# A change to a kernel

A Trainium2 kernel in raw Bass. Each change is traced through the code before it is run; then its result is given, and at the end why.

## The inputs

From the reference program:

~~~python
kernel_name = 'mk_macaron_d1_jaxref_r8_5804a2'
~~~

The reference program's inputs, by name, type and shape:

~~~text
L0_attn_x: float32 [16, 256, 128]
L0_attn_Wq: float32 [128, 128]
L0_attn_bq: float32 [128]
L0_attn_Wk: float32 [128, 32]
L0_attn_bk: float32 [32]
L0_attn_Wv: float32 [128, 32]
L0_attn_bv: float32 [32]
L0_attn_Wc: float32 [32, 64]
L0_attn_We: float32 [64, 32]
L0_attn_Wo: float32 [128, 128]
L0_attn_bo: float32 [128]
L0_attn_gamma: float32 [128]
L0_attn_beta: float32 [128]
L0_ffn_W_gate_router: float32 [128, 8]
L0_ffn_expert_bias: float32 [8]
L0_ffn_Wg: float32 [8, 128, 96]
L0_ffn_Wu: float32 [8, 128, 96]
L0_ffn_Wd: float32 [8, 96, 128]
L0_ffn_Wg_s: float32 [128, 96]
L0_ffn_Wu_s: float32 [128, 96]
L0_ffn_Wd_s: float32 [96, 128]
~~~

## The kernel

This version passes the check below. Parts that the changes do not touch are left out, as marked.

~~~python
from contextlib import ExitStack
import concourse.bass as bass
from concourse import mybir
ALU = mybir.AluOpType
ACT = mybir.ActivationFunctionType
F32 = mybir.dt.float32
F32R = mybir.dt.float32r
U32 = mybir.dt.uint32
AX_X = mybir.AxisListType.X
P = 128
LN_EPS = 1e-5
DEN_EPS = 1e-6
ROUTE_EPS = 1e-20
TILES = 4
CHUNK = TILES * P
STEPS = 7
Y_TABLE = [
    ["in_stat", "in_norm", "ffn_hidden", "out_down", "out_copy", "end_div", "end_oT", "end_o_hi", "end_o_lo"],
    ["ffn_hidden", "end_proj", "out_T", "end_res", "out_add", "end_norm"],
    ["att_stat", "ffn_hidden", "in_yT", "in_hi", "in_lo", "x_copy", "att_norm", "end_x2"],
    ["in_route", "in_exp", "in_sel:0", "ffn_hidden", "in_sel:1", "att_yT", "att_hi", "att_lo", "in_sel:2"],
    ["in_sel:3", "ffn_hidden", "in_sel:4", "att_qkv:0", "att_qkv:1", "att_exp:0", "att_exp:1", "att_feat:0",
     "in_sel:5", "att_feat:1", "in_sel:6"],
    ["in_sel:7", "ffn_hidden", "in_sel:8", "att_kv:0", "att_kv:1", "att_kv:2", "att_kv:3"],
    ["in_sel:9", "ffn_hidden", "in_sel:10", "in_sel:11", "in_sel:12", "in_sel:13", "in_wT", "in_wT_copy"],
]
X_TABLE = [
    ["in_stat", "ffn_hidden", "out_down", "out_copy", "in_norm", "att_cum:0", "att_cum_copy:0", "att_mul:0"],
    ["ffn_hidden", "out_T", "out_add", "att_cum:1", "att_cum_copy:1", "att_mul:1"],
    ["ffn_hidden", "att_red:0", "in_yT", "in_hi", "in_lo", "x2_copy", "out_store", "att_cum:2", "att_cum_copy:2",
     "att_mul:2"],
    ["in_route", "in_exp", "att_red:1", "ffn_hidden", "in_sel:0", "att_cum:3", "att_cum_copy:3", "att_mul:3"],
    ["in_sel:1", "ffn_hidden", "in_sel:2", "att_red:2", "in_sel:3"],
    ["in_sel:4", "ffn_hidden", "in_sel:5", "in_sel:6", "att_red:3", "in_sel:7", "att_beta"],
    ["in_sel:8", "ffn_hidden", "in_sel:9", "in_sel:10", "in_sel:11", "in_sel:12", "in_sel:13", "in_wT",
     "in_wT_copy"],
]
def broadcast_free(ap, axis, n):
    names = [f"a{i}" for i in range(len(ap.shape))]
    new = names[:axis] + ["z"] + names[axis:]
    if axis < len(names):
        joined = names[:axis] + [f"(z {names[axis]})"] + names[axis + 1:]
    else:
        joined = names[:-1] + [f"({names[-1]} z)"]
    shape = list(ap.shape)
    shape.insert(axis, n)
    return ap.rearrange(f"{' '.join(joined)} -> {' '.join(new)}", z=1).to_broadcast(shape)
def macaron_kernel(nc, x, Wq, bq, Wk, bk, Wv, bv, Wc, We, Wo, bo, gamma, beta,
                   Wr, expert_bias, Wg, Wu, Wd, Wg_s, Wu_s, Wd_s, out):
    B, S, D = x.shape
    KV = Wk.shape[1]
    L = Wc.shape[1]
    E, _, FE = Wg.shape
    FS = Wg_s.shape[1]
    FR = E * FE
    HD = 8
    G = KV // HD
    H = D // HD
    R = H // G
    QKV = D + 2 * KV
    V1 = HD + 1
    KVC = G * HD * V1
    NCH = B * S // CHUNK
    assert D == P and FR % P == 0 and FR // P + 1 == STEPS and S == 2 * P and NCH >= 4
    x_dram = x.rearrange("b s d -> (b s) d").rearrange("(c i p) d -> c p i d", i=TILES, p=P)
    out_dram = out.rearrange("b s d -> (b s) d").rearrange("(c i p) d -> c p i d", i=TILES, p=P)
    with ExitStack() as ctx:
        def sb(name, shape, dt=F32):
            return ctx.enter_context(nc.sbuf_tensor(name, shape, dt))
        def sem(name):
            return ctx.enter_context(nc.semaphore(name))
        wg_raw, wu_raw = sb("wg_raw", [P, FR + FS]), sb("wu_raw", [P, FR + FS])
        wd = sb("wd", [P, STEPS, D])
        wr_raw = sb("wr_raw", [P, E])
        wqkv_raw = sb("wqkv_raw", [P, QKV])
# ... lines 76 to 80 left out
        gamma_b, beta_b, ebias_b = sb("gamma_b", [P, D]), sb("beta_b", [P, D]), sb("ebias_b", [P, E])
        wg_hi, wg_lo = sb("wg_hi", [P, FR + FS], F32R), sb("wg_lo", [P, FR + FS], F32R)
        wu_hi, wu_lo = sb("wu_hi", [P, FR + FS], F32R), sb("wu_lo", [P, FR + FS], F32R)
        wr_hi, wr_lo = sb("wr_hi", [P, E], F32R), sb("wr_lo", [P, E], F32R)
# ... lines 85 to 90 left out
        spread_raw, spread = sb("spread_raw", [2 * E, FR]), sb("spread", [2 * E, FR], F32R)
# ... lines 92 to 101 left out
        fyT_hi = [sb(f"fyT_hi{i}", [P, CHUNK], F32R) for i in range(2)]
        fyT_lo = [sb(f"fyT_lo{i}", [P, CHUNK], F32R) for i in range(2)]
        exp_neg, denom, score, biased = (sb(n, [P, TILES, E]) for n in ("exp_neg", "denom", "score", "biased"))
        top_val, top_idx = sb("top_val", [P, TILES, 8]), sb("top_idx", [P, TILES, 8], U32)
# ... lines 106 to 110 left out
        route_parts = sb("route_parts", [P, TILES, 2 * E], F32R)
        wT = [sb(f"wT{i}", [2 * E, CHUNK], F32R) for i in range(2)]
        silu_g = [sb(f"silu_g{i}", [P, CHUNK]) for i in range(2)]
        gated = [sb(f"gated{i}", [P, CHUNK]) for i in range(2)]
        hidden = sb("hidden", [P, STEPS, CHUNK])
        downT = sb("downT", [P, CHUNK])
        ayT_hi, ayT_lo = sb("ayT_hi", [P, CHUNK], F32R), sb("ayT_lo", [P, CHUNK], F32R)
# ... lines 118 to 128 left out
        def bank(name):
            return ctx.enter_context(nc.psum_tensor(name, [P, 512], F32))
        ps_gate, ps_up = [bank("ps_gate0"), bank("ps_gate1")], [bank("ps_up0"), bank("ps_up1")]
        ps_w, ps_down, ps_f, ps_a = bank("ps_w"), bank("ps_down"), bank("ps_f"), bank("ps_a")
        w_loaded, small_loaded = sem("w_loaded"), sem("small_loaded")
        x_loaded, x_copied, x2_copied = sem("x_loaded"), sem("x_copied"), sem("x2_copied")
        zeroed, masks_made, consts_made = sem("zeroed"), sem("masks_made"), sem("consts_made")
        dve_consts = sem("dve_consts")
        fold_ready, fold_copied = sem("fold_ready"), sem("fold_copied")
        hi_made, weights_split = sem("hi_made"), sem("weights_split")
        stats_made = {k: sem(f"stats_made_{k}") for k in "FAZ"}
        moments_made = {k: sem(f"moments_made_{k}") for k in "FAZ"}
        eps_added = {k: sem(f"eps_added_{k}") for k in "FAZ"}
        rstd_made = {k: sem(f"rstd_made_{k}") for k in "FAZ"}
        norm_made = {k: sem(f"norm_made_{k}") for k in "FAZ"}
        fyT_ready, fyT_hi_made, fyT_lo_made = sem("fyT_ready"), sem("fyT_hi_made"), sem("fyT_lo_made")
        logits_ready, exp_made, sel_chain, w_made = (
            sem("logits_ready"), sem("exp_made"), sem("sel_chain"), sem("w_made"))
        wT_ready, wT_copied = sem("wT_ready"), sem("wT_copied")
        gate_ready, up_ready, silu_made, gated_made, hidden_made = (
            sem("gate_ready"), sem("up_ready"), sem("silu_made"), sem("gated_made"), sem("hidden_made"))
        down_ready, down_copied, out_ready, out_added = (
            sem("down_ready"), sem("down_copied"), sem("out_ready"), sem("out_added"))
        ayT_ready, ayT_hi_made, ayT_lo_made = sem("ayT_ready"), sem("ayT_hi_made"), sem("ayT_lo_made")
        qkv_ready, qkv_read, feat_made = sem("qkv_ready"), sem("qkv_read"), sem("feat_made")
        kv_made, cum_ready, cum_copied, prod_made, red_made = (
            sem("kv_made"), sem("cum_ready"), sem("cum_copied"), sem("prod_made"), sem("red_made"))
        den_chain, o_made = sem("den_chain"), sem("o_made")
        oT_ready, oT_hi_made, oT_lo_made = sem("oT_ready"), sem("oT_hi_made"), sem("oT_lo_made")
        z_ready, z_added, z_scaled, x2_made, beta_added = (
            sem("z_ready"), sem("z_added"), sem("z_scaled"), sem("x2_made"), sem("beta_added"))
        out_stored = sem("out_stored")
        waits_passed = sem("waits_passed")
        SEL_CHAIN = 14
        def slot1(c):
            return c if isinstance(c, int) and c < 2 else 2 * c - 2
        def slot2(c):
            return c + NCH if isinstance(c, int) and c >= NCH - 2 else 2 * c + 3
        def need(eng, semaphore, value):
            if not isinstance(value, int) or value > 0:
                eng.wait_ge(semaphore, value)
        def need_apart(eng, semaphore, value):
            if not isinstance(value, int) or value > 0:
                eng.wait_ge(semaphore, value).then_inc(waits_passed, 1)
        def walk(eng, do):
            def entry(name, args):
                name, *number = name.split(":")
                if name in do:
                    do[name](*args, *map(int, number))
            def ffn_args(which, c):
                slot = slot1(c) if which == 1 else slot2(c)
                return slot, slot % 2 if isinstance(slot, int) else which - 1, which, c
            def run(ffn, table, args):
                for m in range(STEPS):
                    if ffn is not None:
                        slot, copy, _, _ = ffn
                        entry("ffn_step", (slot, copy, m, (copy + m) % 2))
                    for name in table[m]:
                        kind = name.split("_")[0]
                        if kind == "ffn" and ffn is not None:
                            entry(name, (slot, copy, m, (copy + m) % 2))
                        elif kind in args:
                            entry(name, args[kind])
            def exists(c):
                return not isinstance(c, int) or 0 <= c < NCH
            def y_args(n):
                args = {}
                if exists(n):
                    args |= {"out": ffn_args(1, n), "att": (n,)}
                if exists(n - 1):
                    args["end"] = (n - 1,)
                if exists(n + 1):
                    args |= {"in": ffn_args(1, n + 1), "x": (n + 1,)}
                return args
            def x_args(n):
                args = {}
                if exists(n - 3):
                    args["out"] = ffn_args(2, n - 3)
                if exists(n - 1):
                    args["att"] = (n - 1,)
                if exists(n - 2):
                    args |= {"in": ffn_args(2, n - 2), "x2": (n - 2,)}
                return args
            def slot_y(n):
                run(ffn_args(2, n - 2) if exists(n - 2) else None, Y_TABLE, y_args(n))
            def slot_x(n):
                run(ffn_args(1, n) if exists(n) else None, X_TABLE, x_args(n))
            entry("x_copy", (0,))
            run(None, Y_TABLE, {"in": ffn_args(1, 0)})
            run(ffn_args(1, 0), Y_TABLE, {"in": ffn_args(1, 1)})
            run(ffn_args(1, 1), Y_TABLE, {"out": ffn_args(1, 0), "att": (0,), "x": (1,)})
            run(None, X_TABLE, {"att": (0,), "in": ffn_args(1, 2)})
            run(ffn_args(1, 2), Y_TABLE, {"out": ffn_args(1, 1), "end": (0,), "att": (1,), "x": (2,)})
            run(None, X_TABLE, x_args(2))
            slot_y(2)
            slot_x(3)
            with eng.Fori(3, NCH - 1) as n:
                slot_y(n)
                slot_x(n + 1)
            slot_y(NCH - 1)
            for n in range(NCH, NCH + 2):
                slot_x(n)
                slot_y(n)
            slot_x(NCH + 2)
        block = ctx.enter_context(nc.Block())
        @block.sync
        def _(sp):
            sp.dma_start(x_next[:], x_dram[0]).then_inc(x_loaded, 16)
            for dst, src in ((wr_raw[:], Wr), (wkv_in[:, 0:KV], Wk), (wkv_in[:, KV:2 * KV], Wv), (wc_in[:], Wc),
                             (we_in[:], We), (bkv_col[:, 0:1], bk.rearrange("(p a) -> p a", a=1)),
                             (bkv_col[:, 1:2], bv.rearrange("(p a) -> p a", a=1)),
                             (wqkv_raw[:, 0:D], Wq), (wo_raw[:], Wo),
                             (bias_raw[:, 0:D], bq.rearrange("(a d) -> a d", a=1)),
                             (bias_raw[:, QKV:QKV + D], bo.rearrange("(a d) -> a d", a=1)),
                             (gamma_b[:], gamma.rearrange("(a d) -> a d", a=1).to_broadcast([P, D])),
                             (beta_b[:], beta.rearrange("(a d) -> a d", a=1).to_broadcast([P, D])),
                             (ebias_b[:], expert_bias.rearrange("(a d) -> a d", a=1).to_broadcast([P, E]))):
                sp.dma_start(dst, src).then_inc(small_loaded, 16)
            sp.dma_start(wd[:, 0:STEPS - 1, :],
                         Wd.rearrange("e f d -> (e f) d").rearrange("(m p) d -> p m d", p=P)).then_inc(w_loaded, 16)
            sp.dma_start(wd[0:FS, STEPS - 1, :], Wd_s).then_inc(w_loaded, 16)
            def x_load(c):
                need_apart(sp, x_copied, c)
                need_apart(sp, norm_made["F"], slot1(c - 1) + 1)
                sp.dma_start(x_next[:], x_dram[c]).then_inc(x_loaded, 16)
            x_load(1)
            x_load(2)
            with sp.Fori(3, NCH) as c:
                x_load(c)
            sp.wait_ge(out_stored, 16 * NCH)
        @block.gpsimd
        def _(pool):
            pool.memset(ident[:], 0.0)
# ... lines 262 to 274 left out
            def normalise(k, slot, source, free):
# ... lines 276 to 286 left out
                last.then_inc(norm_made[k], 1)
            def in_norm(slot, copy, which, c):
                def free():
                    need(pool, fyT_ready, slot)
                normalise("F", slot, x_next if which == 1 else x2, free)
            def att_norm(c):
                def free():
                    need(pool, z_added, c)
                normalise("A", c, x1, free)
            def att_beta(c):
                need(pool, x2_made, c)
                need(pool, out_added, slot1(c) + 1)
                pool.tensor_tensor(x1_beta[:], x1[:], broadcast_free(beta_b[:], 1, TILES), ALU.add
                                   ).then_inc(beta_added, 1)
            def end_norm(c):
                def free():
                    need(pool, z_scaled, c)
                normalise("Z", c, att_z, free)
            def att_kv(c, i):
                need(pool, feat_made, 2 * c + i // 2 + 1)
                if i == 0:
                    need(pool, cum_ready, TILES * c)
                key = qk_feat[:, i, D:D + KV].rearrange("p (g f) -> p g f", g=G)
                pool.tensor_tensor(kv[:, i, :].rearrange("p (g f v) -> p g f v", g=G, f=HD),
                                   broadcast_free(key, 3, V1), broadcast_free(v_ones[:, i], 2, HD), ALU.mult
                                   ).then_inc(kv_made, 1)
            def att_mul(c, i):
                need(pool, cum_copied, TILES * c + i + 1)
                need(pool, red_made, TILES * c + i - 1)
                for g in range(G):
                    qf = qk_feat[:, i, g * R * HD:(g + 1) * R * HD].rearrange("p (r f) -> p r f", r=R)
                    cum = kv_cum[:, i % 2, g * HD * V1:(g + 1) * HD * V1].rearrange("p (f v) -> p f v", f=HD)
                    dst = prod[:, i % 2, g * R * HD * V1:(g + 1) * R * HD * V1]
                    last = pool.tensor_tensor(dst.rearrange("p (r f v) -> p r f v", r=R, f=HD),
                                              broadcast_free(qf, 3, V1), broadcast_free(cum, 1, R), ALU.mult)
                last.then_inc(prod_made, 1)
            walk(pool, {"in_norm": in_norm, "att_norm": att_norm, "end_norm": end_norm, "att_beta": att_beta,
                        "att_kv": att_kv, "att_mul": att_mul})
        @block.scalar
        def _(act):
            act.dma_start(wg_raw[:, 0:FR].rearrange("p (e f) -> p e f", e=E), Wg.rearrange("e d f -> d e f")
                          ).then_inc(w_loaded, 16)
            act.dma_start(wu_raw[:, 0:FR].rearrange("p (e f) -> p e f", e=E), Wu.rearrange("e d f -> d e f")
                          ).then_inc(w_loaded, 16)
            act.dma_start(wg_raw[:, FR:FR + FS], Wg_s).then_inc(w_loaded, 16)
            act.dma_start(wu_raw[:, FR:FR + FS], Wu_s).then_inc(w_loaded, 16)
            act.wait_ge(small_loaded, 16 * 14)
            act.copy(wr_hi[:], wr_raw[:]).then_inc(hi_made, 1)
            act.wait_ge(w_loaded, 16 * 6)
            act.copy(wg_hi[:], wg_raw[:]).then_inc(hi_made, 1)
            act.copy(wu_hi[:], wu_raw[:]).then_inc(hi_made, 1)
            act.wait_ge(fold_copied, 4)
            act.copy(wqkv_hi[:], wqkv_raw[:]).then_inc(hi_made, 1)
            act.copy(wo_hi[:], wo_raw[:]).then_inc(hi_made, 1)
            act.copy(bias_hi[:], bias_raw[:]).then_inc(hi_made, 1)
            def x_copy(c):
                need(act, x_loaded, 16 * (c + 1))
                need(act, out_added, slot1(c - 1) + 1 if not (isinstance(c, int) and c == 0) else 0)
                act.copy(x_cur[:], x_next[:]).then_inc(x_copied, 1)
            def out_store(slot, copy, which, c):
                if which == 2:
                    need(act, out_added, slot + 1)
                    act.dma_start(out_dram[c], y_out[:]).then_inc(out_stored, 16)
            def x2_copy(c):
                need(act, x2_made, c + 1)
                if not (isinstance(c, int) and c == 0):
                    need(act, out_added, slot2(c - 1) + 1)
                act.copy(x2_cur[:], x2[:]).then_inc(x2_copied, 1)
            def in_hi(slot, copy, which, c):
                need(act, fyT_ready, slot + 1)
                act.copy(fyT_hi[copy][:], ps_f[:]).then_inc(fyT_hi_made, 1)
            def in_exp(slot, copy, which, c):
                need(act, logits_ready, slot + 1)
                need(act, w_made, slot)
                act.activation(exp_neg[:], ps_f[:, 0:TILES * E].rearrange("p (i e) -> p i e", e=E), ACT.Exp,
                               scale=-1.0).then_inc(exp_made, 1)
            def in_wT_copy(slot, copy, which, c):
                need(act, wT_ready, slot + 1)
                act.copy(wT[copy][:], ps_f[0:2 * E, :]).then_inc(wT_copied, 1)
            def ffn_step(slot, copy, m, b):
                rows = P if m < STEPS - 1 else FS
                need(act, gate_ready, STEPS * slot + m + 1)
                need(act, hidden_made, STEPS * slot + m - 1)
                act.activation(silu_g[b][0:rows, :], ps_gate[b][0:rows, :], ACT.Silu).then_inc(silu_made, 1)
            def out_copy(slot, copy, which, c):
                need(act, down_ready, slot + 1)
                need(act, out_ready, slot)
                act.copy(downT[:], ps_down[:]).then_inc(down_copied, 1)
            def att_hi(c):
                need(act, ayT_ready, c + 1)
                act.copy(ayT_hi[:], ps_a[:]).then_inc(ayT_hi_made, 1)
            def att_exp(c, j):
                t = slice(2 * j, 2 * j + 2)
                need(act, qkv_ready, 2 * c + j + 1)
                if j == 0:
# ... lines 382 to 389 left out
                last.then_inc(qkv_read, 1)
            def att_cum_copy(c, i):
                need(act, cum_ready, TILES * c + i + 1)
                need(act, prod_made, TILES * c + i - 1)
                act.copy(kv_cum[:, i % 2, :], ps_a[:, 0:KVC]).then_inc(cum_copied, 1)
            def end_o_hi(c):
                need(act, oT_ready, c + 1)
                act.copy(oT_hi[:], ps_a[:]).then_inc(oT_hi_made, 1)
            walk(act, {"x_copy": x_copy, "x2_copy": x2_copy, "out_store": out_store, "in_hi": in_hi, "in_exp": in_exp, "in_wT_copy": in_wT_copy,
                       "ffn_step": ffn_step, "out_copy": out_copy, "att_hi": att_hi, "att_exp": att_exp,
                       "att_cum_copy": att_cum_copy, "end_o_hi": end_o_hi})
        @block.vector
        def _(dve):
# ... lines 403 to 406 left out
            dve.wait_ge(masks_made, 1)
            dve.tensor_copy(spread[:], spread_raw[:])
            dve.tensor_copy(ones_row[:], ones[0:1, :]).then_inc(consts_made, 1)
            dve.wait_ge(fold_ready, 1)
# ... lines 411 to 424 left out
            def statistics(k, slot, source):
                for i in range(TILES):
                    last = dve.bn_stats(stats[k][:, i, :], source[:, i, :])
                last.then_inc(stats_made[k], 1)
                need(dve, stats_made[k], slot + 1)
                need_apart(dve, norm_made[k], slot)
                for i in range(TILES):
                    last = dve.bn_aggr(moments[k][:, i, :], stats[k][:, i, :])
                last.then_inc(moments_made[k], 1)
            def in_stat(slot, copy, which, c):
                if which == 1:
                    need(dve, x_loaded, 16 * (c + 1))
                    statistics("F", slot, x_next)
                else:
                    need(dve, x2_made, c + 1)
                    statistics("F", slot, x2)
            def in_lo(slot, copy, which, c):
                need(dve, fyT_hi_made, slot + 1)
                dve.tensor_tensor(fyT_lo[copy][:], ps_f[:], fyT_hi[copy][:].bitcast(F32), ALU.subtract
                                  ).then_inc(fyT_lo_made, 1)
            def in_sel(slot, copy, which, c, k):
                wait = need_apart if k in (3, 4) else need
                if k > 0:
                    wait(dve, sel_chain, SEL_CHAIN * slot + k - (k == 6))
                if k == 0:
                    need(dve, exp_made, slot + 1)
                    need(dve, wT_ready, slot)
                    ins = dve.tensor_scalar(denom[:], exp_neg[:], 1.0, None, ALU.add)
                if k == 1:
                    ins = dve.reciprocal(score[:], denom[:])
# ... lines 455 to 471 left out
                if k == 10:
                    ins = dve.tensor_scalar(pick_sum_eps[:], pick_sum[:], ROUTE_EPS, None, ALU.add)
                if k == 11:
                    ins = dve.reciprocal(pick_inv[:], pick_sum_eps[:])
                if k == 12:
                    ins = dve.tensor_tensor(route_w[:], picked[:], broadcast_free(pick_inv[:], 2, E), ALU.mult)
                if k == 13:
                    ins = dve.tensor_copy(route_parts[:, :, 0:E], route_w[:])
                ins.then_inc(sel_chain, 1)
                if k == 13:
                    need(dve, sel_chain, SEL_CHAIN * (slot + 1))
                    dve.tensor_tensor(route_parts[:, :, E:2 * E], route_w[:], route_parts[:, :, 0:E].bitcast(F32),
                                      ALU.subtract).then_inc(w_made, 1)
            def ffn_step(slot, copy, m, b):
                routed = m < STEPS - 1
                rows = P if routed else FS
                need(dve, silu_made, STEPS * slot + m + 1)
                need(dve, up_ready, STEPS * slot + m + 1)
                if routed:
                    dve.tensor_tensor(gated[b][:], silu_g[b][:], ps_up[b][:], ALU.mult).then_inc(gated_made, 1)
                else:
                    dve.tensor_tensor(hidden[0:rows, m, :], silu_g[b][0:rows, :], ps_up[b][0:rows, :], ALU.mult
                                      ).then_inc(hidden_made, 1)
            def ffn_hidden(slot, copy, m, b):
                if m < STEPS - 1:
                    need(dve, gated_made, (STEPS - 1) * slot + m + 1)
                    dve.tensor_tensor(hidden[:, m, :], gated[b][:], ps_w[:], ALU.mult).then_inc(hidden_made, 1)
            def out_add(slot, copy, which, c):
                need(dve, out_ready, slot + 1)
                if which == 1:
                    need(dve, x_copied, c + 1)
                    need(dve, beta_added, c)
                    src, dst = x_cur, x1
                else:
                    need(dve, x2_copied, c + 1)
                    need(dve, out_stored, 16 * c)
                    src, dst = x2_cur, y_out
                dve.scalar_tensor_tensor(out=dst[:], in0=ps_f[:].rearrange("p (i d) -> p i d", i=TILES), scalar=0.5,
                                         in1=src[:], op0=ALU.mult, op1=ALU.add).then_inc(out_added, 1)
            def att_stat(c):
                need(dve, out_added, slot1(c) + 1)
                statistics("A", c, x1)
            def att_lo(c):
                need(dve, ayT_hi_made, c + 1)
                dve.tensor_tensor(ayT_lo[:], ps_a[:], ayT_hi[:].bitcast(F32), ALU.subtract).then_inc(ayT_lo_made, 1)
            def att_feat(c, j):
                t = slice(2 * j, 2 * j + 2)
                need(dve, qkv_read, 2 * c + j + 1)
                if j == 0:
                    need(dve, prod_made, TILES * c)
                dve.scalar_tensor_tensor(out=qk_feat[:, t, :], in0=qk_exp[:, t, :], scalar=1.0,
                                         in1=qk_relu[:, t, :], op0=ALU.min, op1=ALU.add).then_inc(feat_made, 1)
            def att_red(c, i):
                need(dve, prod_made, TILES * c + i + 1)
                dve.tensor_reduce(num_den[:, i], prod[:, i % 2, :].rearrange("p (h f v) -> p h v f", h=H, f=HD),
                                  AX_X, ALU.add).then_inc(red_made, 1)
            def end_div(c):
                need(dve, red_made, TILES * (c + 1))
                dve.tensor_scalar(den_eps[:], num_den[:, :, :, HD], DEN_EPS, None, ALU.add).then_inc(den_chain, 1)
                need(dve, den_chain, 2 * c + 1)
                dve.reciprocal(den_inv[:], den_eps[:]).then_inc(den_chain, 1)
                need(dve, den_chain, 2 * c + 2)
                need(dve, oT_ready, c)
                dve.tensor_tensor(att_o[:].rearrange("p i (h v) -> p i h v", h=H), num_den[:, :, :, 0:HD],
                                  broadcast_free(den_inv[:], 3, HD), ALU.mult).then_inc(o_made, 1)
            def end_o_lo(c):
                need(dve, oT_hi_made, c + 1)
                dve.tensor_tensor(oT_lo[:], ps_a[:], oT_hi[:].bitcast(F32), ALU.subtract).then_inc(oT_lo_made, 1)
            def end_res(c):
                need(dve, z_ready, c + 1)
                need(dve, norm_made["Z"], c)
                dve.tensor_tensor(att_z[:], ps_a[:].rearrange("p (i d) -> p i d", i=TILES), normed["A"][:], ALU.add
                                  ).then_inc(z_added, 1)
                need(dve, z_added, c + 1)
                statistics("Z", c, att_z)
            def end_x2(c):
                need(dve, norm_made["Z"], c + 1)
                dve.tensor_tensor(z_gamma[:], normed["Z"][:], broadcast_free(gamma_b[:], 1, TILES), ALU.mult
                                  ).then_inc(z_scaled, 1)
                need(dve, z_scaled, c + 1)
                need(dve, beta_added, c + 1)
                need(dve, x2_copied, c)
                if not (isinstance(c, int) and c == 0):
                    need(dve, norm_made["F"], slot2(c - 1) + 1)
                dve.tensor_tensor(x2[:], z_gamma[:], x1_beta[:], ALU.add).then_inc(x2_made, 1)
# ... lines 557 to 561 left out
        def _(pe):
# ... lines 563 to 568 left out
            pe.wait_ge(fold_copied, 1)
            pe.matmul(ps_a[0:KV, 0:KV], wcT[:], we_in[:], start=True, stop=True).then_inc(fold_ready, 1)
            pe.wait_ge(fold_copied, 2)
            for j in range(2):
                pe.matmul(ps_a[:, j * KV:(j + 1) * KV], wkvT[:, j, :], wce[:], start=True, stop=True)
            for j in range(2):
                last = pe.matmul(ps_a[0:1, (2 + j) * KV:(3 + j) * KV], bkv_col[:, j:j + 1], wce[:],
                                 start=True, stop=True)
            last.then_inc(fold_ready, 1)
            pe.wait_ge(weights_split, 6)
            pe.wait_ge(consts_made, 1)
            pe.wait_ge(w_loaded, 16 * 6)
            def in_yT(slot, copy, which, c):
                need(pe, norm_made["F"], slot + 1)
                output_came = isinstance(slot, int) and slot >= 2 * NCH - 2
                need(pe, out_added, slot if output_came else slot - 1)
                if isinstance(slot, int) and slot in (2, 3):
                    need(pe, qkv_read, 2 * (slot - 1))
                for i in range(TILES):
                    last = pe.transpose(ps_f[:, i * P:(i + 1) * P], normed["F"][:, i, :], ident[:])
                last.then_inc(fyT_ready, 1)
            def in_route(slot, copy, which, c):
                need(pe, fyT_lo_made, slot + 1)
                for i in range(TILES):
                    dst, t = ps_f[:, i * E:(i + 1) * E], slice(i * P, (i + 1) * P)
                    pe.matmul(dst, fyT_hi[copy][:, t], wr_hi[:], start=True, stop=False)
                    pe.matmul(dst, fyT_hi[copy][:, t], wr_lo[:], start=False, stop=False)
                    last = pe.matmul(dst, fyT_lo[copy][:, t], wr_hi[:], start=False, stop=True)
                last.then_inc(logits_ready, 1)
            def in_wT(slot, copy, which, c):
                need(pe, w_made, slot + 1)
                if which == 1 and not (isinstance(c, int) and c <= 2):
                    need(pe, qkv_read, 2 * c)
                for i in range(TILES):
                    last = pe.transpose(ps_f[0:2 * E, i * P:(i + 1) * P], route_parts[:, i, :].bitcast(F32), ident[:])
                last.then_inc(wT_ready, 1)
            def down(slot, m):
                rows = P if m < STEPS - 1 else FS
                need(pe, hidden_made, STEPS * slot + m + 1)
                if m == 0:
                    need(pe, down_copied, slot)
                last = pe.matmul(ps_down[:], wd[0:rows, m, :], hidden[0:rows, m, :], start=(m == 0),
                                 stop=(m == STEPS - 1))
                if m == STEPS - 1:
                    last.then_inc(down_ready, 1)
            def split_matmul(dst, w_hi, w_lo, y_hi, y_lo):
                pe.matmul(dst, w_hi, y_hi, start=True, stop=False)
                pe.matmul(dst, w_hi, y_lo, start=False, stop=False)
                return pe.matmul(dst, w_lo, y_hi, start=False, stop=True)
            def ffn_step(slot, copy, m, b):
                routed = m < STEPS - 1
                rows = P if routed else FS
                f = slice(m * P, m * P + rows)
                t = STEPS * slot + m
                if m == 0:
                    need(pe, wT_copied, slot + 1)
                need(pe, silu_made, t - 1)
                split_matmul(ps_gate[b][0:rows, :], wg_hi[:, f], wg_lo[:, f], fyT_hi[copy][:], fyT_lo[copy][:]
                             ).then_inc(gate_ready, 1)
                need(pe, hidden_made, t - 1)
                last = split_matmul(ps_up[b][0:rows, :], wu_hi[:, f], wu_lo[:, f], fyT_hi[copy][:],
                                    fyT_lo[copy][:])
                if routed:
                    need(pe, hidden_made, t)
                    last = pe.matmul(ps_w[:], spread[:, f], wT[copy][:], start=True, stop=True)
                last.then_inc(up_ready, 1)
                if m >= 2:
                    down(slot, m - 2)
            def out_down(slot, copy, which, c):
                down(slot, STEPS - 2)
                down(slot, STEPS - 1)
            def out_T(slot, copy, which, c):
                need(pe, down_copied, slot + 1)
                if isinstance(slot, int) and slot == 2 * NCH - 3:
                    need(pe, qkv_read, 2 * NCH)
                need(pe, wT_copied, slot + 1)
                for i in range(TILES):
                    last = pe.transpose(ps_f[:, i * P:(i + 1) * P], downT[:, i * P:(i + 1) * P], ident[:])
                last.then_inc(out_ready, 1)
            def att_yT(c):
                need(pe, norm_made["A"], c + 1)
                need(pe, z_added, c)
                for i in range(TILES):
                    last = pe.transpose(ps_a[:, i * P:(i + 1) * P], normed["A"][:, i, :], ident[:])
                last.then_inc(ayT_ready, 1)
            def bias_and_split(dst, y_hi, y_lo, w_hi, w_lo, cols):
                pe.matmul(dst, ones_row[:], bias_hi[:, cols], start=True, stop=False)
                pe.matmul(dst, ones_row[:], bias_lo[:, cols], start=False, stop=False)
                pe.matmul(dst, y_hi, w_hi[:], start=False, stop=False)
                pe.matmul(dst, y_hi, w_lo[:], start=False, stop=False)
                return pe.matmul(dst, y_lo, w_hi[:], start=False, stop=True)
            def att_qkv(c, j):
                if j == 0:
                    need(pe, ayT_lo_made, c + 1)
                elif isinstance(c, int) and c in (0, 1, NCH - 1):
                    need(pe, out_added, slot1(c) + 1)
                else:
                    need(pe, exp_made, slot1(c + 1) + 1)
                for i in range(2):
                    t = slice((2 * j + i) * P, (2 * j + i + 1) * P)
                    last = bias_and_split((ps_a, ps_f)[j][:, i * QKV:(i + 1) * QKV], ayT_hi[:, t], ayT_lo[:, t],
                                          wqkv_hi, wqkv_lo, slice(0, QKV))
                last.then_inc(qkv_ready, 1)
            def att_cum(c, i):
                need(pe, kv_made, TILES * c + i + 1)
                if i == 0:
                    need(pe, qkv_read, 2 * c + 2)
                else:
                    need(pe, cum_copied, TILES * c + i)
                if i % 2:
                    pe.matmul(ps_a[:, 0:KVC], ones[:], kv[:, i - 1, :], start=True, stop=False)
                pe.matmul(ps_a[:, 0:KVC], tri[:], kv[:, i, :], start=(i % 2 == 0), stop=True).then_inc(cum_ready, 1)
            def end_oT(c):
                need(pe, o_made, c + 1)
                need(pe, cum_copied, TILES * (c + 1))
                for i in range(TILES):
                    last = pe.transpose(ps_a[:, i * P:(i + 1) * P], att_o[:, i, :], ident[:])
                last.then_inc(oT_ready, 1)
            def end_proj(c):
                need(pe, oT_lo_made, c + 1)
                for i in range(TILES):
                    t = slice(i * P, (i + 1) * P)
                    last = bias_and_split(ps_a[:, t], oT_hi[:, t], oT_lo[:, t], wo_hi, wo_lo, slice(QKV, QKV + D))
                last.then_inc(z_ready, 1)
# ... lines 693 to 695 left out
_INS = ["L0_attn_x", "L0_attn_Wq", "L0_attn_bq", "L0_attn_Wk", "L0_attn_bk", "L0_attn_Wv", "L0_attn_bv",
# ... lines 697 to 699 left out
def kernel(**inputs):
# ... lines 701 to 706 left out
    for name in _INS:
        a = _np.ascontiguousarray(inputs[name])
        arrays[f"in_{name}"] = a
        args.append(nc.dram_tensor(f"in_{name}", a.shape, _mybir.dt.from_np(a.dtype), kind="ExternalInput").ap())
    shape = inputs["L0_attn_x"].shape
    args.append(nc.dram_tensor("out_0", shape, _mybir.dt.float32, kind="ExternalOutput").ap())
# ... lines 713 to 716 left out
~~~

## The check

Each version is built for the chip and then run in the instruction-level simulator with its race detector on. The run must end, and the outputs must be finite and agree with the reference within bounds. A version can fail by a data race, a semaphore race, a deadlock, NaN or inf, wrong values, a read of memory that it has not written, or a refusal by the build. The simulator fills memory that was never written with NaN and refuses most reads of bytes that still belong to an earlier tile.

## Change 1, to the kernel above

~~~diff
--- before.py
+++ after.py
@@ -15,25 +15,26 @@
 CHUNK = TILES * P
 STEPS = 7
 Y_TABLE = [
-    ["in_stat", "in_norm", "ffn_hidden", "out_down", "out_copy", "end_div", "end_oT", "end_o_hi", "end_o_lo"],
-    ["ffn_hidden", "end_proj", "out_T", "end_res", "out_add", "end_norm"],
+    ["in_stat", "in_norm", "now_sel:11", "now_sel:12", "now_sel:13", "ffn_hidden", "now_wT", "now_wT_copy", "out_down",
+     "out_copy", "end_div", "end_oT", "end_o_hi"],
+    ["ffn_hidden", "end_o_lo", "end_proj", "out_T", "end_res", "out_add", "end_norm"],
     ["att_stat", "ffn_hidden", "in_yT", "in_hi", "in_lo", "x_copy", "att_norm", "end_x2"],
-    ["in_route", "in_exp", "in_sel:0", "ffn_hidden", "in_sel:1", "att_yT", "att_hi", "att_lo", "in_sel:2"],
-    ["in_sel:3", "ffn_hidden", "in_sel:4", "att_qkv:0", "att_qkv:1", "att_exp:0", "att_exp:1", "att_feat:0",
-     "in_sel:5", "att_feat:1", "in_sel:6"],
-    ["in_sel:7", "ffn_hidden", "in_sel:8", "att_kv:0", "att_kv:1", "att_kv:2", "att_kv:3"],
-    ["in_sel:9", "ffn_hidden", "in_sel:10", "in_sel:11", "in_sel:12", "in_sel:13", "in_wT", "in_wT_copy"],
+    ["ffn_hidden", "in_route", "att_yT", "att_hi", "att_lo"],
+    ["ffn_hidden", "att_qkv:0", "att_qkv:1", "in_exp", "att_exp:0", "att_exp:1", "in_sel:0", "in_sel:1", "att_feat:0",
+     "in_sel:2", "att_feat:1", "in_sel:3"],
+    ["in_sel:4", "ffn_hidden", "in_sel:5", "in_sel:6", "att_kv:0", "att_kv:1", "att_kv:2", "att_kv:3"],
+    ["in_sel:7", "ffn_hidden", "in_sel:8", "in_sel:9", "in_sel:10"],
 ]
 X_TABLE = [
-    ["in_stat", "ffn_hidden", "out_down", "out_copy", "in_norm", "att_cum:0", "att_cum_copy:0", "att_mul:0"],
+    ["in_stat", "in_norm", "now_sel:11", "now_sel:12", "now_sel:13", "ffn_hidden", "now_wT", "now_wT_copy", "out_down",
+     "out_copy", "att_cum:0", "att_cum_copy:0", "att_mul:0"],
     ["ffn_hidden", "out_T", "out_add", "att_cum:1", "att_cum_copy:1", "att_mul:1"],
-    ["ffn_hidden", "att_red:0", "in_yT", "in_hi", "in_lo", "x2_copy", "out_store", "att_cum:2", "att_cum_copy:2",
-     "att_mul:2"],
-    ["in_route", "in_exp", "att_red:1", "ffn_hidden", "in_sel:0", "att_cum:3", "att_cum_copy:3", "att_mul:3"],
-    ["in_sel:1", "ffn_hidden", "in_sel:2", "att_red:2", "in_sel:3"],
+    ["ffn_hidden", "in_yT", "in_hi", "in_lo", "x2_copy", "out_store", "att_cum:2", "att_cum_copy:2",
+     "att_red:0", "att_mul:2"],
+    ["in_route", "ffn_hidden", "in_exp", "att_cum:3", "att_cum_copy:3", "att_red:1", "att_mul:3"],
+    ["in_sel:0", "ffn_hidden", "in_sel:1", "att_red:2", "in_sel:2", "in_sel:3"],
     ["in_sel:4", "ffn_hidden", "in_sel:5", "in_sel:6", "att_red:3", "in_sel:7", "att_beta"],
-    ["in_sel:8", "ffn_hidden", "in_sel:9", "in_sel:10", "in_sel:11", "in_sel:12", "in_sel:13", "in_wT",
-     "in_wT_copy"],
+    ["in_sel:8", "ffn_hidden", "in_sel:9", "in_sel:10"],
 ]
 def broadcast_free(ap, axis, n):
     names = [f"a{i}" for i in range(len(ap.shape))]
@@ -145,8 +146,9 @@
         logits_ready, exp_made, sel_chain, w_made = (
             sem("logits_ready"), sem("exp_made"), sem("sel_chain"), sem("w_made"))
         wT_ready, wT_copied = sem("wT_ready"), sem("wT_copied")
-        gate_ready, up_ready, silu_made, gated_made, hidden_made = (
-            sem("gate_ready"), sem("up_ready"), sem("silu_made"), sem("gated_made"), sem("hidden_made"))
+        gate_ready, up_ready, silu_made, hidden_made = (
+            sem("gate_ready"), sem("up_ready"), sem("silu_made"), sem("hidden_made"))
+        gated_made, weight_ready = sem("gated_made"), sem("weight_ready")
         down_ready, down_copied, out_ready, out_added = (
             sem("down_ready"), sem("down_copied"), sem("out_ready"), sem("out_added"))
         ayT_ready, ayT_hi_made, ayT_lo_made = sem("ayT_ready"), sem("ayT_hi_made"), sem("ayT_lo_made")
@@ -187,6 +189,8 @@
                         kind = name.split("_")[0]
                         if kind == "ffn" and ffn is not None:
                             entry(name, (slot, copy, m, (copy + m) % 2))
+                        elif kind == "now" and ffn is not None:
+                            entry(name.replace("now", "in"), ffn)
                         elif kind in args:
                             entry(name, args[kind])
             def exists(c):
@@ -244,9 +248,9 @@
                              (beta_b[:], beta.rearrange("(a d) -> a d", a=1).to_broadcast([P, D])),
                              (ebias_b[:], expert_bias.rearrange("(a d) -> a d", a=1).to_broadcast([P, E]))):
                 sp.dma_start(dst, src).then_inc(small_loaded, 16)
-            sp.dma_start(wd[:, 0:STEPS - 1, :],
+            sp.dma_start(wd[:, 1:STEPS, :],
                          Wd.rearrange("e f d -> (e f) d").rearrange("(m p) d -> p m d", p=P)).then_inc(w_loaded, 16)
-            sp.dma_start(wd[0:FS, STEPS - 1, :], Wd_s).then_inc(w_loaded, 16)
+            sp.dma_start(wd[0:FS, 0, :], Wd_s).then_inc(w_loaded, 16)
             def x_load(c):
                 need_apart(sp, x_copied, c)
                 need_apart(sp, norm_made["F"], slot1(c - 1) + 1)
@@ -324,12 +328,12 @@
                         "att_kv": att_kv, "att_mul": att_mul})
         @block.scalar
         def _(act):
-            act.dma_start(wg_raw[:, 0:FR].rearrange("p (e f) -> p e f", e=E), Wg.rearrange("e d f -> d e f")
+            act.dma_start(wg_raw[:, FS:FS + FR].rearrange("p (e f) -> p e f", e=E), Wg.rearrange("e d f -> d e f")
                           ).then_inc(w_loaded, 16)
-            act.dma_start(wu_raw[:, 0:FR].rearrange("p (e f) -> p e f", e=E), Wu.rearrange("e d f -> d e f")
+            act.dma_start(wu_raw[:, FS:FS + FR].rearrange("p (e f) -> p e f", e=E), Wu.rearrange("e d f -> d e f")
                           ).then_inc(w_loaded, 16)
-            act.dma_start(wg_raw[:, FR:FR + FS], Wg_s).then_inc(w_loaded, 16)
-            act.dma_start(wu_raw[:, FR:FR + FS], Wu_s).then_inc(w_loaded, 16)
+            act.dma_start(wg_raw[:, 0:FS], Wg_s).then_inc(w_loaded, 16)
+            act.dma_start(wu_raw[:, 0:FS], Wu_s).then_inc(w_loaded, 16)
             act.wait_ge(small_loaded, 16 * 14)
             act.copy(wr_hi[:], wr_raw[:]).then_inc(hi_made, 1)
             act.wait_ge(w_loaded, 16 * 6)
@@ -364,7 +368,7 @@
                 need(act, wT_ready, slot + 1)
                 act.copy(wT[copy][:], ps_f[0:2 * E, :]).then_inc(wT_copied, 1)
             def ffn_step(slot, copy, m, b):
-                rows = P if m < STEPS - 1 else FS
+                rows = P if m > 0 else FS
                 need(act, gate_ready, STEPS * slot + m + 1)
                 need(act, hidden_made, STEPS * slot + m - 1)
                 act.activation(silu_g[b][0:rows, :], ps_gate[b][0:rows, :], ACT.Silu).then_inc(silu_made, 1)
@@ -483,7 +487,7 @@
                     dve.tensor_tensor(route_parts[:, :, E:2 * E], route_w[:], route_parts[:, :, 0:E].bitcast(F32),
                                       ALU.subtract).then_inc(w_made, 1)
             def ffn_step(slot, copy, m, b):
-                routed = m < STEPS - 1
+                routed = m > 0
                 rows = P if routed else FS
                 need(dve, silu_made, STEPS * slot + m + 1)
                 need(dve, up_ready, STEPS * slot + m + 1)
@@ -493,8 +497,9 @@
                     dve.tensor_tensor(hidden[0:rows, m, :], silu_g[b][0:rows, :], ps_up[b][0:rows, :], ALU.mult
                                       ).then_inc(hidden_made, 1)
             def ffn_hidden(slot, copy, m, b):
-                if m < STEPS - 1:
-                    need(dve, gated_made, (STEPS - 1) * slot + m + 1)
+                if m > 0:
+                    need(dve, gated_made, (STEPS - 1) * slot + m)
+                    need(dve, weight_ready, (STEPS - 1) * slot + m)
                     dve.tensor_tensor(hidden[:, m, :], gated[b][:], ps_w[:], ALU.mult).then_inc(hidden_made, 1)
             def out_add(slot, copy, which, c):
                 need(dve, out_ready, slot + 1)
@@ -603,7 +608,7 @@
                     last = pe.transpose(ps_f[0:2 * E, i * P:(i + 1) * P], route_parts[:, i, :].bitcast(F32), ident[:])
                 last.then_inc(wT_ready, 1)
             def down(slot, m):
-                rows = P if m < STEPS - 1 else FS
+                rows = P if m > 0 else FS
                 need(pe, hidden_made, STEPS * slot + m + 1)
                 if m == 0:
                     need(pe, down_copied, slot)
@@ -616,24 +621,28 @@
                 pe.matmul(dst, w_hi, y_lo, start=False, stop=False)
                 return pe.matmul(dst, w_lo, y_hi, start=False, stop=True)
             def ffn_step(slot, copy, m, b):
-                routed = m < STEPS - 1
-                rows = P if routed else FS
-                f = slice(m * P, m * P + rows)
+                rows = P if m > 0 else FS
+                f = slice(0, FS) if m == 0 else slice(FS + (m - 1) * P, FS + m * P)
                 t = STEPS * slot + m
                 if m == 0:
-                    need(pe, wT_copied, slot + 1)
+                    need(pe, fyT_lo_made, slot + 1)
                 need(pe, silu_made, t - 1)
                 split_matmul(ps_gate[b][0:rows, :], wg_hi[:, f], wg_lo[:, f], fyT_hi[copy][:], fyT_lo[copy][:]
                              ).then_inc(gate_ready, 1)
-                need(pe, hidden_made, t - 1)
-                last = split_matmul(ps_up[b][0:rows, :], wu_hi[:, f], wu_lo[:, f], fyT_hi[copy][:],
-                                    fyT_lo[copy][:])
-                if routed:
-                    need(pe, hidden_made, t)
-                    last = pe.matmul(ps_w[:], spread[:, f], wT[copy][:], start=True, stop=True)
-                last.then_inc(up_ready, 1)
+                if m == 2:
+                    need(pe, hidden_made, t - 1)
+                else:
+                    need(pe, gated_made, (STEPS - 1) * slot + m - 2 + (m == 0))
+                split_matmul(ps_up[b][0:rows, :], wu_hi[:, f], wu_lo[:, f], fyT_hi[copy][:], fyT_lo[copy][:]
+                             ).then_inc(up_ready, 1)
                 if m >= 2:
                     down(slot, m - 2)
+                if m > 0:
+                    if m == 1:
+                        need(pe, wT_copied, slot + 1)
+                    need(pe, hidden_made, t)
+                    pe.matmul(ps_w[:], spread[:, (m - 1) * P:m * P], wT[copy][:], start=True, stop=True
+                              ).then_inc(weight_ready, 1)
             def out_down(slot, copy, which, c):
                 down(slot, STEPS - 2)
                 down(slot, STEPS - 1)
@@ -641,7 +650,7 @@
                 need(pe, down_copied, slot + 1)
                 if isinstance(slot, int) and slot == 2 * NCH - 3:
                     need(pe, qkv_read, 2 * NCH)
-                need(pe, wT_copied, slot + 1)
+                need(pe, wT_copied, slot + 2 if not (isinstance(slot, int) and slot == 2 * NCH - 1) else slot + 1)
                 for i in range(TILES):
                     last = pe.transpose(ps_f[:, i * P:(i + 1) * P], downT[:, i * P:(i + 1) * P], ident[:])
                 last.then_inc(out_ready, 1)
~~~

### Trace

1. Hunks in order.
- Tables: `in_sel:11`–`13`, `in_wT` and `in_wT_copy` leave the end of the "in" run and become `now_*` entries in column 0 of the run whose FFN uses them. `in_exp`, `end_o_lo`, `att_red` and some selections move.
- Semaphores: `weight_ready` is new.
- `walk`: `now_*` maps to `in_*` with the `ffn` tuple, only when `ffn is not None`.
- Weight loads: the shared expert moves to row block 0 of `wd` and columns 0:FS of `wg_raw` and `wu_raw`.
- ACT, DVE and PE `ffn_step`, `ffn_hidden`, `down`: the short step is now m = 0. `ps_w` gets its own semaphore and a later position. The wait for `ps_up` becomes `gated_made`.
- `out_T`: the wait on `wT_copied` rises from slot + 1 to slot + 2, except at slot 2*NCH-1.

2. Does the name mapping work? `"now_sel:11"` has kind `now`, becomes `in_sel:11`, and `entry` splits it and appends 11 to (slot, copy, which, c). This matches `in_sel(slot, copy, which, c, k)`. With `ffn` None and no key "now" in `args`, the entry is skipped.

3. Layout. Routed weights fill FS:FS+FR and the shared ones 0:FS. PE slices 0:FS at m = 0 and FS+(m-1)*P up to FS+m*P after that, ending at FS+6P = FS+FR. `wd[:, 1:STEPS]` holds six blocks and `wd[0:FS, 0]` the shared one. `down` reads FS rows at m = 0, so the unloaded rows of block 0 are not read. `spread[:, (m-1)*P:m*P]` covers 0:FR. The widths agree.

4. Counts. `gated_made` and `weight_ready` rise six times a slot, at m = 1..6, and `ffn_hidden` waits for 6*slot + m on both. `hidden_made` still rises seven times a slot in order of m, so `down`'s STEPS*slot+m+1 is right.

5. Is `ps_up[b]` free when PE writes it? The buffer was last read at t-2.
- m = 0: the reader is step 5 of slot s-1, gated count 6s-1, and the formula gives 6s-2+1. Equal.
- m = 2: the reader is the shared step, hidden count 7s+1 = t-1. Equal.
- m ≥ 3: 6s+m-2. Equal.
- m = 1: the reader is step 6 of slot s-1, count 6s, and the formula gives 6s-1, one short. Before that step, however, PE passes `out_down` for slot s-1, whose `down(slot, STEPS - 1)` waits for `hidden_made` 7s, and that hidden product follows the gated one. Slot 1's run has out slot 0 and slot 2's has out slot 1. In the tail, `slot_x(NCH)` puts out slot 2NCH-3 before FFN slot 2NCH-2. The shortfall is covered.

6. `ps_w`: the matmul at m waits for `hidden_made` t, which is step m-1's product, so the old reader is done. `wT[copy]` is covered by `wT_copied` slot+1 at m = 1. `gated[b]` and `silu_g[b]` are ordered by ACT's wait for `hidden_made` t-1 before `silu_made`.

7. Column 0 of an FFN run at slot s: DVE does `ffn_step`, `in_stat`, `now_sel:11..13`, and increments `w_made`. PE does gate and up, then `in_wT`. ACT does silu, then `in_wT_copy`. PE at m = 1 then waits for `wT_copied`, whose producers sit earlier on the other queues. No cycle appears here. In column 4, `att_qkv:1` waits for `exp_made`, and ACT reaches `in_exp` after its own step 4, whose gate PE has already issued; `logits_ready` came in column 3. No cycle either.

8. `ps_f` in steady state. `in_wT` with which 1 and c = n+1 waits for `qkv_read` 2(n+1), covering chunk n's second QKV half. `out_T` for slot s-1 waits for `wT_copied` s+1, covering the `in_wT` of slot s in the same run. `in_yT` waits for `out_added`. Early runs: out slot 0 beside FFN 1 waits for 2, out slot 1 beside FFN 2 waits for 3, and out slot 2 beside FFN 3 (`slot_y(2)`) waits for 4. Each is met by the `now_wT` in column 0 of the same run.

9. The new `out_T` wait assumes that an FFN at slot+1 runs beside the output of slot. Does that hold in the tail? `slot_y(NCH - 1)` runs FFN `ffn_args(2, NCH-3)`: slot2 = 2(NCH-3)+3 = 2NCH-3. Its `now_wT_copy` brings `wT_copied` to 2NCH-2. Its `out_T` is for slot1(NCH-1) = 2NCH-4 and waits for 2NCH-2, which is met.

10. Next comes `slot_x(NCH)`. `run(ffn_args(1, n) if exists(n) else None, ...)` gets None, because n = NCH does not exist. The args are out = `ffn_args(2, NCH-3)`, slot 2NCH-3; att NCH-1; in = `ffn_args(2, NCH-2)`, slot 2NCH-2; x2 NCH-2. With `ffn` None all `now_*` entries are skipped, and X_TABLE no longer has an `in_wT`. Column 1 makes PE issue `out_T` for slot 2NCH-3. The exemption tests `slot == 2 * NCH - 1`, which is false, so PE waits for `wT_copied` 2NCH-1.

11. Who could bring it there? Only the copy for slot 2NCH-2 could. Its `now_wT` is issued by PE itself in `slot_y(NCH)`, where FFN is `ffn_args(2, NCH-2)`, later on the same queue. ACT's copy waits for `wT_ready` 2NCH-1, which PE cannot raise while it waits. With NCH = 4, `out_T` of slot 5 waits for 7, slots 0..5 give 6, and the seventh transpose lies behind the wait. The cycle needs no particular timing. `slot_x(NCH + 1)` has the same form: out slot 2NCH-2 waits for 2NCH while slot 2NCH-1 is transposed later.

12. Could the old table have held it off? Before the change the "in" entries of `slot_x(NCH)` included `in_wT` for 2NCH-2, and the wait was only slot+1. That `in_wT` also stood behind `out_T` on PE's queue; the wait has been raised, and nothing ahead of it supplies the missing increment.

13. Remaining places. `end_o_lo` in column 1 comes before PE's `end_proj` finishes, and PE's `ffn_step` there is issued first, so DVE is fed. `att_red:0` still precedes the `red_made` wait of `att_mul:2`. Single-buffered selection data is guarded by `in_sel:0` waiting for `wT_ready` slot and by `in_exp` waiting for `w_made` slot. The omitted bodies of `in_sel`, `att_exp` and `normalise` are not judged.

14. Ranking: no race follows from the printed lines. The one-short count at m = 1 is covered by `out_down`. The tail wait in `out_T` at slot 2NCH-3 is certain on every schedule: PE stops, the output of chunk NCH-3 is not added, and SP's final `out_stored` wait is never met. The forecast is a hang in the tail.

Verdict before the run: it deadlocks (chance of passing: 3 in 100).

### Result

The version deadlocked.

~~~text
DeadlockException: Deadlock detected!
simulate(): machine quiescent with 13 timeline(s) still parked — deadlock:
  Core 0: ACT waits for PE, PE waits for ACT.
  The program has branches, so an instruction said to be still to come may never run.
  Core 0: ACT is stuck at I-1058 (EventSemaphore, just before kernel.py:398): cum_ready (Sem154) is 29 and must be >= 30. PE I-3915 (Matmult, kernel.py:689) would add 1, but comes 6 instructions after I-3908, where PE is stuck; 2 more instructions would add to it.
  Core 0: PE is stuck at I-3908 (Matmult, kernel.py:655): wT_copied (Sem136) is 14 and must be >= 15. ACT I-1080 (TensorCopy, kernel.py:369) would add 1, but comes 16 instructions after I-1058, where ACT is stuck; 1 more instruction would add to it.
  Core 0: PL is stuck at I-508 (EventSemaphore, just before kernel.py:324): cum_copied (Sem155) is 29 and must be >= 30. ACT I-1059 (TensorCopy, kernel.py:398) would add 1, but comes 1 instruction after I-1058, where ACT is stuck; 2 more instructions would add to it.
  Core 0: SP is stuck at I-4180 (UnconditionalBranch, just after kernel.py:257): out_stored (Sem168) is 80 and must be >= 128. ACT I-1066 (DMACopy, kernel.py:353) would add 16, b
~~~

## Trying a fix

Steps 10 and 11 found it. The final 128 for `out_stored` makes NCH 8, so PE's wait for `wT_copied` 15 at 14 is `out_T` of slot 13; ACT's needed copy follows its `cum_ready` wait. Slot 14 has the same slip, so the exemption must cover slots 13 to 15.

~~~diff
--- before.py
+++ after.py
@@ -651,5 +651,5 @@
                 if isinstance(slot, int) and slot == 2 * NCH - 3:
                     need(pe, qkv_read, 2 * NCH)
-                need(pe, wT_copied, slot + 2 if not (isinstance(slot, int) and slot == 2 * NCH - 1) else slot + 1)
+                need(pe, wT_copied, slot + 2 if not (isinstance(slot, int) and slot >= 2 * NCH - 3) else slot + 1)
                 for i in range(TILES):
                     last = pe.transpose(ps_f[:, i * P:(i + 1) * P], downT[:, i * P:(i + 1) * P], ident[:])
~~~

Slots 13, 14 and 15 now wait for 14, 15 and 16, copies of FFN runs already walked. At slot 13 `ps_f` is guarded by `qkv_read` 2 * NCH; at slot 14 its last transpose is the copied one. Slot 12 still waits for 14, which its own run supplies. No count or space changes. The remaining risk is a race or tail fault hidden by the hang, perhaps in lines left out. Chance of passing: 88 in 100.

The patched version passed the check.

The run bears out the tail hang as the fault that failed the check. The patch cures it: slots 13 to 15 wait only for copies that earlier runs supply, and slots 0 to 12 keep the raised wait. It gives up neither overlap nor any part of the change. The hang had stopped PE before slot 14's wait, so that repair was not tested alone. The patched version was not run on a chip.

## Why change 1 failed

A queue cannot pass a wait whose increment depends on its own later instruction; this follows from the code. Before the change, `out_T` asked for its own slot's copy, which earlier runs had supplied. Where a next FFN ran beside it, PE's wait at m = 0 already covered the next slot's copy. A chip would hang too, since the debugging page of the Trainium skill names unsatisfiable semaphore waits as a cause (not run).

The trace in hindsight. The forecast before the first run was right, for the real cause. Steps 10 and 11 decided it. Step 11 worked with NCH = 4; the run had 8, with the same form. It followed the cycle through ACT's later `wT_ready` wait, whereas ACT parked earlier, at `cum_ready`.

Step 1 is false in "The wait for `ps_up` becomes `gated_made`": at m = 2 it stays `hidden_made`, as step 5 has it.

The second site in step 11, slot 14 waiting for 16, was not reached; the patched version asks 15 there. Step 5's one-short count at m = 1, 6s-1 against 6s, stays in the patched version, which passed with `out_down` as the cover. Step 13 leaves omitted bodies unjudged.

To carry over. When a wait is raised because a producer moved into a neighbouring slot's run, compute it for every prologue and tail run where that neighbour is None. Check that the increment is not later on the waiting engine's own queue.
